# A change to a kernel

A Trainium2 kernel in raw Bass. Each change is traced through the code before it is run; then its result is given, and at the end why.

## The inputs

From the reference program:

~~~python
kernel_name = 'mk_gps_d4_gnn_r32_4ba3d9'
~~~

The reference program's inputs, by name, type and shape:

~~~text
x: float32 [3125, 256]
src: int32 [50000]
dst: int32 [50000]
edge_attr_128: float32 [50000, 128]
edge_type_2: int32 [50000]
L0_gnn_W1: float32 [256, 256]
L0_gnn_att_src1: float32 [4, 64]
L0_gnn_att_dst1: float32 [4, 64]
L0_gnn_b1: float32 [256]
L0_gnn_W2: float32 [256, 256]
L0_gnn_att_src2: float32 [4, 64]
L0_gnn_att_dst2: float32 [4, 64]
L0_gnn_b2: float32 [256]
L0_mix_Wq: float32 [256, 256]
L0_mix_bq: float32 [256]
L0_mix_Wk: float32 [256, 256]
L0_mix_bk: float32 [256]
L0_mix_Wv: float32 [256, 256]
L0_mix_bv: float32 [256]
L0_mix_Wfc: float32 [256, 256]
L0_mix_bfc: float32 [256]
L0_ffn_gate_w: float32 [256, 8]
L0_ffn_gate_b: float32 [8]
L0_ffn_W1: float32 [8, 256, 512]
L0_ffn_b1: float32 [8, 512]
L0_ffn_W2: float32 [8, 512, 256]
L0_ffn_b2: float32 [8, 256]
L1_gnn_W1: float32 [256, 256]
L1_gnn_W2: float32 [256, 256]
L1_mix_w_qkv: float32 [256, 768]
L1_mix_b_qkv: float32 [768]
L1_mix_kln_g: float32 [32]
L1_mix_kln_b: float32 [32]
L1_mix_vln_g: float32 [32]
L1_mix_vln_b: float32 [32]
L1_mix_w1: float32 [256, 256]
L1_mix_b1: float32 [256]
L1_mix_w2: float32 [256, 256]
L1_mix_b2: float32 [256]
L1_ffn_gate_w: float32 [256, 8]
L1_ffn_gate_b: float32 [8]
L1_ffn_w1: float32 [8, 256, 1024]
L1_ffn_b1: float32 [8, 1024]
L1_ffn_w2: float32 [8, 1024, 256]
L1_ffn_b2: float32 [8, 256]
L2_gnn_Wn: float32 [256, 256]
L2_gnn_bn: float32 [256]
L2_gnn_We: float32 [256, 128]
L2_gnn_be: float32 [256]
L2_gnn_attn: float32 [1, 1, 256]
L2_mix_W_qkv: float32 [256, 384]
L2_mix_W_out: float32 [128, 256]
L2_mix_b_out: float32 [256]
L2_ffn_gate_w: float32 [256, 16]
L2_ffn_gate_b: float32 [16]
L2_ffn_w1: float32 [16, 256, 512]
L2_ffn_b1: float32 [16, 512]
L2_ffn_w2: float32 [16, 512, 256]
L2_ffn_b2: float32 [16, 256]
L2_ffn_gamma: float32 [256]
L2_ffn_beta: float32 [256]
L3_gnn_Wk: float32 [2, 256, 256]
L3_gnn_Wq: float32 [2, 256, 256]
L3_gnn_Wv: float32 [2, 256, 256]
L3_gnn_Wa: float32 [2, 256, 256]
L3_gnn_Watt: float32 [2, 32, 2, 8, 8]
L3_gnn_Wmsg: float32 [2, 32, 2, 8, 8]
L3_gnn_pri: float32 [2, 32, 2]
L3_gnn_skip: float32 [2]
L3_mix_w_qkv: float32 [1536, 256]
L3_mix_w_out: float32 [256, 512]
L3_mix_b_out: float32 [256]
L3_ffn_router_w: float32 [8, 256]
L3_ffn_w1: float32 [8, 256, 256]
L3_ffn_b1: float32 [8, 256]
L3_ffn_w2: float32 [8, 256, 256]
L3_ffn_b2: float32 [8, 256]
~~~

## The kernel

This version passes the check below. Parts that the changes do not touch are left out, as marked.

~~~python
from contextlib import ExitStack
import concourse.bass as bass
from concourse import mybir
F32 = mybir.dt.float32
BF16 = mybir.dt.bfloat16
I32 = mybir.dt.int32
U32 = mybir.dt.uint32
ALU = mybir.AluOpType
ACT = mybir.ActivationFunctionType
AX = mybir.AxisListType
N, D, E = 3125, 256, 50000
P = 125
NT = N // P
# ... lines 14 to 50 left out
        self.nc, self.ins, self.out = nc, ins, out
        self.spent = []
    def dram(self, name, shape, dt=F32):
        return self.nc.dram_tensor(name, shape, dt, kind="Internal").ap()
class Phase:
    def __init__(self, core, name):
        self.core, self.nc, self.name = core, core.nc, name
# ... lines 58 to 69 left out
    def sb(self, name, shape, dt=F32):
        return self.ctx.enter_context(self.nc.sbuf_tensor(f"{self.name}_{name}", shape, dt))
    def psum(self, name, shape, dt=F32):
        return self.ctx.enter_context(self.nc.psum_tensor(f"{self.name}_{name}", shape, dt))
    def sem(self, name):
        self.sems.append(self.nc.alloc_semaphore(f"{self.name}_{name}"))
        return self.sems[-1]
# ... lines 77 to 79 left out
    core.ident = keep.sb("ident", [128, 128])
    core.ones = keep.sb("ones", [128, 128])
    core.tri = keep.sb("tri", [128, 128])
    core.low = keep.sb("low", [128, 128])
    core.iota = keep.sb("iota", [128, 128])
    core.iotap = keep.sb("iotap", [128, 1])
    core.minusp = keep.sb("minusp", [128, 1])
# ... lines 87 to 102 left out
def sort_edges(core, keep):
    ins = core.ins
    core.e_src = keep.sb("e_src", [128, TE], I32)
    core.e_srct = keep.sb("e_srct", [128, TE], I32)
    core.e_row = keep.sb("e_row", [128, TE])
    core.e_minusrow = keep.sb("e_minusrow", [128, TE])
    core.e_loc = keep.sb("e_loc", [128, TE])
    core.e_first = keep.sb("e_first", [128, TE])
    core.t_dst = keep.sb("t_dst", [104, 4])
    core.t_open = keep.sb("t_open", [104, 4])
    core.e_ee = keep.sb("e_ee", [128, TE])
    core.e_blk = keep.sb("e_blk", [1, TE], I32)
    core.locrow = core.dram("locrow", (TE * 128,))
    core.locrow16 = core.dram("locrow16", (TE * 128,), BF16)
    core.resets = core.dram("resets", (2, TE, 128))
    core.chain = core.dram("chain", (3, 2 * TE))
# ... lines 119 to 128 left out
    with Phase(core, "prep") as keep2:
        dstc = keep2.sb("dst", [128, EC])
# ... lines 131 to 302 left out
        with Phase(core, "place") as ph:
# ... lines 304 to 319 left out
            ee = ph.sb("ee", [128, 4, G])
# ... lines 321 to 340 left out
            def _(pe):
# ... lines 342 to 347 left out
                def look(g, b):
# ... lines 349 to 455 left out
    with Phase(core, "cols") as ph:
        R, J = 104, 4
# ... lines 458 to 475 left out
        loaded, cols, turned, rows, stored, windows = (ph.sem("loaded"), ph.sem("cols"), ph.sem("turned"), ph.sem("rows"),
                                                       ph.sem("stored"), ph.sem("windows"))
        made, back, flagged, flags_in, chained = (ph.sem("made"), ph.sem("back"), ph.sem("flagged"), ph.sem("flags_in"), ph.sem("chained"))
# ... lines 479 to 509 left out
        def _(pe):
# ... lines 511 to 513 left out
            mm.then_inc(turned, 1)
# ... lines 515 to 518 left out
            mm.then_inc(back, 1)
        @block.vector
        def _(v):
# ... lines 522 to 528 left out
            v.wait_ge(turned, 1)
            v.tensor_copy(drow[:, :, :], pt[:, :, :])
            v.drain()
            v.sem_inc(rows, 1)
# ... lines 533 to 576 left out
            v.wait_ge(back, 1)
            v.tensor_copy(core.e_row[:, :], pc[:, 0, 0:TE])
            v.tensor_scalar(core.e_minusrow[:, :], pc[:, 0, 0:TE], -1.0, None, ALU.mult)
            v.tensor_copy(core.e_first[:, :], pc[:, 1, 0:TE])
            v.tensor_copy(core.e_loc[:, :], pc[:, 2, 0:TE])
def blocks_of(core, engine, first, n):
    _, blks = core.nc.values_load_multi_w_load_instructions(
# ... lines 584 to 590 stand in the diff
    NM = 2 if kind == "hgt" else 4
    W = table.shape[1]
    F = D if kind == "hgt" else 0
    X = F + D
    WO = D + H + (H if kind == "gat" else 0)
    QT = 1 if kind == "ee" else CT // 4
    LT = BF16 if kind == "gat" else F32
    with Phase(core, name) as ph:
        ix = ph.sb("ix", [128, 2 * NB, CT], I32) if kind == "hgt" else None
# ... lines 600 to 604 left out
        top = ph.sb("top", [R, 2, 128])
# ... lines 606 to 608 left out
        rows = ph.psum("rows", [R, 512])
        back = ph.psum("back", [128, 512])
        backv = back[:, 0:R].rearrange("p (t h) -> p t h", h=H)
        if kind != "ee":
            hot = ph.sb("hot", [128, 2, CT * 128], LT)
            found = ph.psum("found", [128, 2, 512])
        if kind == "gat":
            sums = ph.sb("sums", [128, CT, H])
            parts = ph.sb("parts", [P, NT, H, 3], BF16)
# ... lines 618 to 623 stand in the diff
        s_mask = [ph.sem(f"mask{b}") for b in range(NM)]
        s_kept = [ph.sem(f"kept{b}") for b in range(4)]
        s_hot, s_found, s_prod, s_raw, s_rows, s_top, s_back, s_x, s_ex, s_msg, s_here, s_out, s_staged, s_added = (
            ph.sem(n) for n in ("hot", "found", "prod", "raw", "rows", "top", "back", "x", "ex", "msg", "here", "out", "staged", "added"))
        block = ph.block()
# ... lines 629 to 631 left out
        def _(gp):
            def indices(k, b):
                gp.tensor_copy(ix[:, b, :], idx[:, bass.ds(k * CT, CT)]).then_inc(s_ix, 1)
            def gather(k, b):
                if later(k, NB):
                    gp.wait_ge(s_out, CT * (k - NB + 1))
                gp.wait_ge(s_ix, k + 1)
                gp.nop(nofuse=True)
                for j in range(CT):
                    gp.indirect_dma_start(g[:, b % NB, j, 0:W], None, table,
                                          bass.IndirectOffsetOnAxis(ap=ix[:, b, j:j + 1].bitcast(U32), axis=0)).then_inc(s_g[b % NB], 16)
# ... lines 643 to 648 stand in the diff
                    for j in range(CT):
                        gp.indirect_dma_start(g[:, k % NB, j, 0:W], None, table,
# ... lines 651 to 656 stand in the diff
                    sp.nop(nofuse=True)
                for i in range(2):
                    sp.dma_start(masks[:, b % NM, i, :], core.resets[i, bass.ds(k * CT, CT), :].unsqueeze(1).to_broadcast([CT, H, 128])
                                 ).then_inc(s_mask[b % NM], 16)
            def load_locs(k, b):
# ... lines 662 to 664 left out
                sp.dma_start(hot[:, b % 2, :], (core.locrow16 if kind == "gat" else core.locrow)[bass.ds(k * CT * 128, CT * 128)].partition_broadcast(128)).then_inc(s_loc[b % 2], 16)
            def keep(h):
                def body(k, b):
                    sp.wait_ge(s_staged, CT * k + HT * (h + 1))
                    sp.dma_start(crow[bass.ds(k * CT + h * HT, HT), :].unsqueeze(0), stage[P:P + 1, b % 2, h * HT:h * HT + HT, 0:D + H]).then_inc(s_kept[h + 2 * (b % 2)], 16)
# ... lines 670 to 677 left out
        def _(pe):
# ... lines 679 to 703 left out
            def turn(k, b):
                pe.wait_ge(s_raw, k + 1)
                if later(k, 1):
                    pe.wait_ge(s_top, k)
                pe.transpose(rows[:, 0:128], raw[:, b % 2, :, :].rearrange("p t h -> p (t h)"), core.ident[:, :]).then_inc(s_rows, 1)
            def turn_back(k, b):
                pe.wait_ge(s_top, k + 1)
# ... lines 711 to 713 left out
                pe.transpose(back[:, 0:R], top[:, b % 2, :], core.ident[0:R, 0:R]).then_inc(s_back, 1)
            def total(h):
                def body(k, b):
                    if h == 0:
                        pe.wait_ge(s_here, QT * (k + 1))
                        if kind != "ee":
                            pe.wait_ge(s_msg, QT * (k + 1))
                    for t in range(h * HT, h * HT + HT):
                        if later(k, 1) or t >= 4:
# ... lines 723 to 728 stand in the diff
                piped(pe, NCH, [(1, turn), (2, total(0)), (1, turn_back), (0, find), (2, total(1))], NB)
            else:
                piped(pe, NCH, [(2, total(0)), (0, whose), (1, turn), (2, total(1)), (1, turn_back), (0, queries)], NB)
        @block.scalar
        def _(act):
            def one_hot(k, b):
                act.wait_ge(s_loc[b % 2], every(k, b, 2, 16))
                act.activation(hot[:, b % 2, :], hot[:, b % 2, :], ACT.Abs, bias=core.minusp[:, 0:1])
                act.drain()
                act.activation(hot[:, b % 2, :], hot[:, b % 2, :], ACT.Relu, bias=core.ones[:, 0:1], scale=-1.0).then_inc(s_hot, 1)
            def rows_here(k, b):
# ... lines 740 to 744 left out
                act.activation(here[:, b % 2, :, :], here[:, b % 2, :, :], ACT.Relu, bias=core.ones[:, 0:1], scale=-1.0).then_inc(s_here, 1)
            def exponent(k, b):
                act.wait_ge(s_x, k + 1)
                to = ex[:, b % 2, :].unsqueeze(2) if kind == "ee" else g[:, b, :, X:X + H]
                act.activation(to, x[:, b % 2, :, :], ACT.Exp).then_inc(s_ex, 1)
            def take(h):
                def body(k, b):
                    if later(k):
                        act.wait_ge(s_kept[h + 2 * (b % 2)], every(k, b, 2, 16) - 16 if isinstance(k, int) else 8 * (k - b % 2))
                        if kind == "hgt":
                            act.wait_ge(s_added, CT * (k - 2) + HT * (h + 1))
                    lo = 0 if kind == "hgt" else 96
                    for t in range(h * HT, h * HT + HT):
# ... lines 758 to 763 stand in the diff
                piped(act, NCH, [(3, take(0)), (3, take(1)), (2, exponent), (0, one_hot), (1, rows_here)], NB)
            else:
                piped(act, NCH, [(1, take(0)), (0, exponent), (1, take(1))], NB)
        @block.vector
        def _(v):
            if kind == "gat":
                v.tensor_copy(parts[:, :, :, 0], look)
                v.drain()
                v.tensor_tensor(left[:, 0, :, :], look, parts[:, :, :, 0], ALU.subtract)
                v.drain()
                v.tensor_copy(parts[:, :, :, 1], left[:, 0, :, :])
                v.drain()
# ... lines 776 to 782 stand in the diff
                if later(k):
                    v.wait_ge(s_back, k - 1)
                    v.wait_ge(s_x, k - 1)
                r = raw[:, b % 2, :, :]
                if kind == "gat":
                    v.wait_ge(s_found, k + 1)
                    v.tensor_reduce(sums[:, :, :], found[:, b % 2, 0:3 * R].rearrange("p (t h s) -> p t h s", h=H, s=3), AX.X, ALU.add)
                    v.drain()
                    v.tensor_tensor(sums[:, :, :], sums[:, :, :], g[:, b, :, D:D + H], ALU.add)
                    v.drain()
                    v.scalar_tensor_tensor(out=r, in0=sums[:, :, :], scalar=0.2, in1=sums[:, :, :], op0=ALU.mult, op1=ALU.max).then_inc(s_raw, 1)
# ... lines 794 to 798 left out
                else:
# ... lines 800 to 803 left out
                    v.tensor_reduce(r, g[:, b, :, 0:D].rearrange("p t (h d) -> p t h d", h=H), AX.X, ALU.add).then_inc(s_raw, 1)
            def scan(k, b):
                v.wait_ge(s_rows, k + 1)
                v.wait_ge(s_mask[b % NM], every(k, b, NM, 32))
                if later(k):
                    v.wait_ge(s_back, k - 1)
                v.tensor_tensor_scan(fwd[:, :], masks[:, b % NM, 0, :], rows[:, 0:128], -BIG, ALU.add, ALU.max)
            def scan_back(k, b):
                v.drain()
                v.tensor_tensor_scan(top[:, b % 2, ::-1], masks[:, b % NM, 1, ::-1], fwd[:, ::-1], -BIG, ALU.add, ALU.max).then_inc(s_top, 1)
# ... lines 814 to 833 left out
            def less(k, b):
                v.wait_ge(s_back, k + 1)
# ... lines 836 to 839 left out
                v.tensor_tensor(x[:, b % 2, :, :], raw[:, b % 2, :, :], backv, ALU.subtract).then_inc(s_x, 1)
                v.tensor_copy(refs[:, :, bass.ds(k, 1)].rearrange("r s o -> r (s o)"), top[:, b % 2, 0:128:127])
            def weigh(q):
                def body(k, b):
# ... lines 844 to 846 left out
                    v.tensor_tensor(m, m, g[:, b, 4 * q:4 * q + 4, X:X + H].unsqueeze(3).to_broadcast([128, 4, H, D // H]), ALU.mult).then_inc(s_msg, 1)
                return body
            blks = [None] * CT
            def add(t):
                def body(k, b):
# ... lines 852 to 858 left out
                    v.tensor_tensor(slot, slot, stage[0:P, b % 2, t, :] if kind == "hgt" else out[0:P, t % 4, 0:WO], ALU.add).then_inc(s_added, 1)
# ... lines 860 to 869 left out
def edge_join(core, name, H, CT, acc, refs, crow, tops):
    NCH, R, J = TE // CT, CT * H, 4
    WA = D + 2 * H
    WC = WA + (H + 1 if tops else 0)
    with Phase(core, name) as ph:
# ... lines 875 to 887 left out
        loaded, parts_in, sel, scaled, fac_ready, turned, hot_s, out_s, joined = (
# ... lines 889 to 1004 left out
def normalize(core, name, src, dst, G=1, gain=None):
    C = src.shape[2]
    W = C // G
    with Phase(core, name) as ph:
# ... lines 1009 to 1013 left out
        TQ = 5 if C <= 512 else 1
        sq = ph.sb("sq", [P, 2, TQ, C])
        less, squared, taken = ph.sem("less"), ph.sem("squared"), ph.sem("taken")
# ... lines 1017 to 1067 left out
def project(core, name, src, w, M, use, bias=None, table=None):
    mode, dst = use
    cuts = [(c, min(c + 512, M)) for c in range(0, M, 512)]
    with Phase(core, name) as ph:
        rows = ph.sb("rows", [P, 4, D])
# ... lines 1073 to 1076 left out
            dst = ph.sb("passing", [P, 4, M])
        s_stored = [ph.sem(f"stored{b}") for b in range(4)]
        s_rows, s_turn, s_xt, s_mm, s_used = ph.sem("rows"), ph.sem("turned"), ph.sem("xt"), ph.sem("mm"), ph.sem("used")
# ... lines 1080 to 1171 left out
    H = C // n
# ... lines 1173 to 1189 left out
def gat(core, name, g, th, x=None, onward=None):
    H, CT = 4, 8
    crow = core.dram(f"{name}_crow", (TE, D + H))
    with Phase(core, name) as ph:
        acc = ph.sb("acc", [P, NT, D + 2 * H])
        refs = ph.sb("refs", [CT * H, 2, TE // CT])
# ... lines 1196 to 1198 left out
def gat_tail(core, name, H, acc, g, x, onward):
    a_s, a_d = g[:, :, D:D + H], g[:, :, D + H:D + 2 * H]
    den, top = acc[:, :, D:D + H], acc[:, :, D + H:D + 2 * H]
    HC, M = D // H, D + 2 * H
# ... lines 1203 to 1207 left out
        s_greatest, s_exp, s_factor, s_scaled, s_sum, s_e, s_y = (
            ph.sem(n) for n in ("greatest", "exp", "factor", "scaled", "sum", "e", "y"))
# ... lines 1210 to 1314 left out
def gram(core, name, kv, K, left, right, out, sums=None):
    C = K // 128
    W = kv.shape[2]
    with Phase(core, name) as ph:
        st = ph.sb("st", [P, 4, W])
        acc = ph.psum("acc", [128, 512])
        ones = ph.psum("ones", [128, 512])
        s_st, s_mm, s_all = ph.sem("st"), ph.sem("mm"), ph.sem("all")
# ... lines 1323 to 1348 left out
def normed_gram(core, name, src, w, K, W, g):
    C, G, Y = K // 128, 2 * K // W, 6
    cuts = [(c, c + 512) for c in range(0, 2 * K, 512)]
    with Phase(core, name) as ph:
# ... lines 1353 to 1359 left out
        kv = ph.psum("kv", [P, 2, len(cuts), 512])
        acc = ph.psum("acc", [128, 512])
        s_w, s_turn, s_xt, s_mm, s_y, s_sq, s_ve, s_sd, s_ln, s_gram = (
# ... lines 1363 to 1441 left out
def head_mask(core, name, mask, W, scale):
    B = 128 // W
    with Phase(core, name) as ph:
# ... lines 1445 to 1449 left out
        def _(gp):
            gp.memset(a[:, :], scale).then_inc(s, 1)
            gp.wait_ge(s, 1)
            gp.affine_select(out=b[:, :].rearrange("p (b w) -> p b w", b=B), in_=a[:, :].rearrange("p (b w) -> p b w", b=B),
                             compare_op=ALU.is_ge, fill=0.0, base=0, pattern=[[-W, B], [0, W]], channel_multiplier=1).then_inc(s, 1)
            gp.wait_ge(s, 2)
            gp.affine_select(out=mask[:, :].rearrange("p (b w) -> p b w", b=B), in_=b[:, :].rearrange("p (b w) -> p b w", b=B),
                             compare_op=ALU.is_ge, fill=0.0, base=W - 1, pattern=[[W, B], [0, W]], channel_multiplier=-1)
def chain(core, name, steps):
    with Phase(core, name) as ph:
        acc = ph.psum("acc", [128, 512])
        mm_s, out_s = ph.sem("mm"), ph.sem("out")
# ... lines 1462 to 1484 left out
def column_softmax(core, name, kv, W):
    with Phase(core, name) as ph:
        top = ph.sb("top", [P, W])
        one = ph.sb("one", [W, 1])
        wide = ph.sb("wide", [W, P])
        low = ph.sb("low", [P, W])
        pa = ph.psum("pa", [128, 512])
        pb = ph.psum("pb", [128, 512])
        s_v, s_p = ph.sem("v"), ph.sem("p")
        block = ph.block()
        @block.tensor
        def _(pe):
            pe.wait_ge(s_v, 1)
            pe.transpose(pa[0:W, 0:P], top[:, :], core.ident[0:P, 0:P]).then_inc(s_p, 1)
            pe.wait_ge(s_v, 2)
            pe.transpose(pb[0:P, 0:W], wide[:, :], core.ident[0:W, 0:W]).then_inc(s_p, 1)
        @block.vector
        def _(v):
            v.tensor_reduce(top[:, :], kv[:, :, 0:W].rearrange("p t d -> p d t"), AX.X, ALU.max).then_inc(s_v, 1)
            v.wait_ge(s_p, 1)
            v.tensor_reduce(one[:, :], pa[0:W, 0:P], AX.X, ALU.max)
            v.drain()
            v.tensor_scalar(wide[:, :], core.ones[0:W, 0:P], one[:, :], None, ALU.mult).then_inc(s_v, 1)
            v.wait_ge(s_p, 2)
            v.tensor_copy(low[:, :], pb[0:P, 0:W])
            v.drain()
            v.tensor_tensor(kv[:, :, 0:W], kv[:, :, 0:W], low[:, :].unsqueeze(1).to_broadcast([P, NT, W]), ALU.subtract)
            v.drain()
    on_scalar(core, f"{name}_exp", lambda act: act.activation(kv[:, :, 0:W], kv[:, :, 0:W], ACT.Exp))
def linear_mix(core, hold, name, src, K, W, scale, kv_w, q_t, out_w, kv_b=None, q_b=None, out_b=None, prepare=None, sums=False, normed=False):
    C = K // 128
    a, cvec = hold
    with Phase(core, f"{name}_kvs") as pk:
        g = pk.sb("g", [128, C, 128])
        m2 = pk.sb("m2", [128, C, D])
        mask = pk.sb("mask", [128, 128])
        qt = pk.sb("qt", [128, C, D])
        sm = pk.sb("sm", [128, 1]) if sums else None
# ... lines 1523 to 1532 left out
        if out_w is not None:
            wo = pk.sb("wo", [128, C, D])
# ... lines 1535 to 1539 left out
        else:
            with Phase(core, f"{name}_kv") as pv:
                kv = pv.sb("kv", [P, NT, 2 * K])
# ... lines 1543 to 1552 left out
        def masked(v):
# ... lines 1554 to 1563 left out
        on_vector(core, f"{name}_masked", masked)
        steps = []
        if out_w is not None:
            steps += [(m2[:, c, :], rsm[:, 0:1] if sums else None, [(g[:, c, :], wo[:, c, :])], None) for c in range(C)]
        steps += [(a[:, i, :], None, [(qt[:, c, 128 * i:128 * i + 128], m2[:, c, :]) for c in range(C)], None) for i in range(2)]
        if q_b is not None:
            steps.append((cvec[:, :], None, [(bqs[:, c, :], m2[:, c, :]) for c in range(C)], bo[:, :] if out_b is not None else None))
        chain(core, f"{name}_chain", steps)
    return {"mix": (a, cvec if (q_b is not None or out_b is not None) else None)}
# ... lines 1573 to 1579 stand in the diff
    kept_xt = onward.get("xt") if wide else None
    passing = onward.get("passing", 0) if wide else 0
    of, s_of = xn if norm else x, None
    mixed = part["acc"] if part else xn
    B0, B1 = (1, 1) if part and wide else (2, 2)
    last_on_vector = onward.get("last") if wide else None
    gain = fetch.get("gain") if fetch else None
    finite = fetch.get("finite") if fetch else False
    TOP = fetch["TOP"] if fetch else 0
    NB = 8
    with Phase(core, name) as ph:
# ... lines 1591 to 1594 left out
        s_eps, s_load, s_x, s_var, s_sd, s_xn = (ph.sem(n) for n in ("eps", "load", "x", "var", "sd", "xn"))
        s_turn, s_xt, s_mm, s_take, s_out = (ph.sem(n) for n in ("turn", "xt", "mm", "take", "out"))
        s_of = s_xn if norm else s_x
        s_half, s_even, s_shift = ph.sem("half"), ph.sem("even"), ph.sem("shift")
        if part:
            HH = part["H"]
            s_back = [ph.sem(f"back{b}") for b in range(4)]
            back = ph.sb("back", [P, 4, D]) if part.get("back") is not None else None
        if mix:
            a, cvec = mix
# ... lines 1605 to 1608 left out
        if passing:
            rows = ph.sb("rows", [P, 4, passing])
        s_store = [ph.sem(f"store{b}") for b in range(4)] if table is not None else []
        if fetch:
            y = ph.sb("y", [P, NB, TOP, D])
            s_in = [ph.sem(f"in{b}") for b in range(NB)]
# ... lines 1615 to 1619 left out
        if wide:
            xt1 = kept_xt if kept_xt is not None else ph.sb("xt1", [128, 2, 2, P])
            pt1 = ph.psum("pt1", [128, 2, 512])
            out1 = ph.psum("out1", [P, B1, len(cuts), 512])
            w, dst = onward["w"], onward["dst"]
# ... lines 1625 to 1631 left out
        def _(sp):
# ... lines 1633 to 1638 left out
            for i in range(NT + 5):
                t = i
                if t < NT and part and back is not None:
                    if t >= 4:
                        sp.wait_ge(s_x, t - 3)
                    sp.dma_start(back[0:PA, t % 4, :], part["back"][P * t:P * t + PA, :]).then_inc(s_back[t % 4], 16)
                    sp.dma_start(back[PA:P, t % 4, :], part["back"][P * t + PA:P * t + P, :]).then_inc(s_back[t % 4], 16)
# ... lines 1646 to 1649 left out
                if t < NT and keep is not None:
                    sp.wait_ge(s_xn, t + 1)
                    sp.dma_start(keep[0][P * t:P * t + PA, :], xn[0:PA, t, :]).then_inc(keep[1], 16)
                    sp.dma_start(keep[0][P * t + PA:P * t + P, :], xn[PA:P, t, :]).then_inc(keep[1], 16)
                t = i - 5
                if t >= 0 and table is not None:
                    sp.wait_ge(s_take, t + 1)
                    if passing > 512:
                        sp.wait_ge(s_half, t + 1)
                    made = rows[:, t % 4, :] if passing else dst[:, t, 0:table.shape[1]]
                    sp.dma_start(table[P * t:P * t + PA, :], made[0:PA]).then_inc(s_store[t % 4], 16)
                    sp.dma_start(table[P * t + PA:P * t + P, :], made[PA:P]).then_inc(s_store[t % 4], 16)
# ... lines 1662 to 1666 left out
        if fetch:
            @block.gpsimd
            def _(gp):
                for t in range(NT):
                    if t >= NB:
                        gp.wait_ge(s_x, t - NB + 1)
                    for k in range(TOP):
                        gp.indirect_dma_start(y[:, t % NB, k, :], None, fetch["ty"],
                                              bass.IndirectOffsetOnAxis(ap=fetch["pos"][:, t, k:k + 1].bitcast(U32), axis=0)).then_inc(s_in[t % NB], 16)
        if mix or wide:
            @block.tensor
            def _(pe):
                for i in range(NT + 5):
# ... lines 1680 to 1697 left out
                    if wide and 0 <= t < NT:
# ... lines 1699 to 1704 left out
                        if square is not None:
                            for k in range(2):
                                pe.matmul(p_square[:, k, 0:D], of[:, t, 128 * k:128 * k + 128], of[:, t, :],
                                          start=t == 0, stop=t == NT - 1, skip_group_check=True)
                                mm = pe.matmul(p_square[:, k, D:D + 1], of[:, t, 128 * k:128 * k + 128], core.ones[0:P, 0:1],
                                               start=False, stop=t == NT - 1, skip_group_check=True)
                            mm.then_inc(s_square, 1)
                    t = i - 5
                    if wide and t >= 0:
                        if t == 0 and loads:
                            pe.wait_ge(s_load, 16 * len(loads))
# ... lines 1716 to 1722 stand in the diff
                                mm = pe.matmul(out1[:, t % B1, n, 0:d - c], xt_of(t)[:, k, :], w[:, k, c:d], start=k == 0, stop=k == 1)
                        mm.then_inc(s_mm, 1)
        @block.scalar
        def _(act):
            if norm:
                act.wait_ge(s_eps, 1)
            for i in range(NT + 6):
                t = i
                if mix and t < NT:
# ... lines 1732 to 1734 left out
                    act.copy(xt0[:, t % 2, :, :].rearrange("p k c -> p (k c)"), pt0[:, t % B0, 0:2 * P]).then_inc(s_xt0, 1)
                if gain is not None and t < NT:
                    act.wait_ge(s_var0, t + 1)
                    act.activation(sd[:, 0, t:t + 1], mv[:, 0, t, 1:2], ACT.Sqrt, bias=eps[:, 0:1]).then_inc(s_sd0, 1)
                t = i - 2
                if norm and 0 <= t < NT:
                    act.wait_ge(s_var, t + 1)
                    act.activation(sd[:, 1, t:t + 1], mv[:, 1, t, 1:2], ACT.Sqrt, bias=eps[:, 0:1]).then_inc(s_sd, 1)
                t = i - 3
                if norm and 0 <= t < NT:
                    act.wait_ge(s_shift, t + 1)
                    act.activation(xn[:, t, :], x[:, t, :], ACT.Identity, bias=mv[:, 1, t, 0:1], scale=sd[:, 1, t:t + 1]).then_inc(s_xn, 1)
                t = i - 4
                if wide and 0 <= t < NT:
                    act.wait_ge(s_turn, t + 1)
                    if t >= 2 and kept_xt is None:
                        act.wait_ge(s_mm, t - 1)
                    act.copy(xt_of(t).rearrange("p k c -> p (k c)"), pt1[:, t % 2, 0:2 * P]).then_inc(s_xt, 1)
                t = i - 6
                if passing > 512 and t >= 0:
                    act.wait_ge(s_mm, t + 1)
# ... lines 1756 to 1761 stand in the diff
            if finite:
                for i, val in enumerate((0.0, 1e4, -1e4)):
                    v.memset(lims[:, i:i + 1], val)
            v.drain()
            v.sem_inc(s_eps, 1)
            def fetched(t):
                v.wait_ge(s_in[t % NB], 16 * TOP * (t // NB + 1))
# ... lines 1769 to 1817 left out
            for i in range(NT + 6):
# ... lines 1819 to 1825 left out
                if 0 <= t < NT:
                    if part:
                        v.wait_ge(s_mm0, t + 1)
                        o = v.scalar_tensor_tensor(out=x[:, t, :], in0=part["old"][:, t, :], scalar=part["rest"], in1=out0[:, t % 2, 0:D], op0=ALU.mult, op1=ALU.add)
                        if back is not None:
                            v.wait_ge(s_back[t % 4], 32 * (t // 4 + 1))
# ... lines 1832 to 1851 left out
                if norm and 0 <= t < NT:
                    v.wait_ge(s_sd, t + 1)
                    v.reciprocal(sd[:, 1, t:t + 1], sd[:, 1, t:t + 1])
# ... lines 1855 to 1857 left out
                t = i - 6
                if wide and t >= 0:
                    v.wait_ge(s_mm, t + 1)
                    if t == 0 and loads:
                        v.wait_ge(s_load, 16 * len(loads))
# ... lines 1863 to 1869 stand in the diff
                            o = v.tensor_tensor(dst[:, t, c:d], out1[:, t % B1, n, 0:d - c], bias[:, c:d], ALU.add)
                        else:
                            o = v.tensor_copy(dst[:, t, c:d], out1[:, t % B1, n, 0:d - c])
                    if len(cuts) > 1 or passing:
                        v.drain()
# ... lines 1875 to 1884 left out
def moe(core, name, settle, fetch, TOP, NE, F, gate_w, gate_b, w1, b1, w2, b2, func, weigh, capacity=None):
    nc, ins = core.nc, core.ins
# ... lines 1887 to 1890 left out
    with Phase(core, name) as ph:
# ... lines 1892 to 1896 left out
        with Phase(core, f"{name}_route") as pr:
# ... lines 1898 to 1903 left out
            before = pr.sb("before", [P, NT + 1, NE])
# ... lines 1905 to 1916 left out
            with Phase(core, f"{name}_gate") as pg:
                gw = pg.sb("gw", [128, 2, NE])
                gb = pg.sb("gb", [P, NE]) if gate_b is not None else None
                loads = [(gw[:, :, :], gate_w.rearrange("(k p) m -> p k m", p=128))]
# ... lines 1921 to 1980 left out
            with Phase(core, f"{name}_rank") as pk:
                pa = pk.psum("pa", [P, 512])
                pb = pk.psum("pb", [P, 512])
                s_mm, s_io = pk.sem("mm"), pk.sem("io")
# ... lines 1985 to 2040 left out
            with Phase(core, f"{name}_invert") as pk:
                NQ, TQ = 5, NT // 5
                low = pk.sb("low", [P, NQ, TQ * TOP, 128], BF16)
# ... lines 2044 to 2048 left out
                s_hot, s_mm = pk.sem("hot"), pk.sem("mm")
# ... lines 2050 to 2184 left out
    a, cvec = hold
    with Phase(core, name) as ph:
        mask = ph.sb("mask", [128, 128])
# ... lines 2188 to 2191 left out
        m2 = ph.sb("m2", [128, 2, D])
# ... lines 2193 to 2199 left out
        s_row, s_rows, s_t, s_ts, s_g, s_gs, s_m, s_ms, s_a = (
            ph.sem(n) for n in ("row", "rows", "t", "ts", "g", "gs", "m", "ms", "a"))
# ... lines 2202 to 2263 left out
def layer0(core, hold, x, xn, s_first):
    ins = core.ins
    with Phase(core, "l0") as ph:
# ... lines 2267 to 2270 left out
        with Phase(core, "l0_mixer") as pm:
# ... lines 2272 to 2278 left out
            with Phase(core, "l0_folds") as pf:
# ... lines 2280 to 2282 left out
                s_in, s_folded, s_cols = pf.sem("in"), pf.sem("folded"), pf.sem("cols")
# ... lines 2284 to 2326 left out
        after = core.dram("l0_gat2_th", (N, D + 4))
# ... lines 2328 to 2331 left out
    ins = core.ins
    moe(core, "f0_moe", settle, fetch, 2, 8, 512, ins["L0_ffn_gate_w"], ins["L0_ffn_gate_b"], ins["L0_ffn_W1"], ins["L0_ffn_b1"],
        ins["L0_ffn_W2"], ins["L0_ffn_b2"], ACT.Gelu, "probs")
def open_layer1(core, hold):
    ins = core.ins
# ... lines 2337 to 2339 left out
         "mask": hold.sb("mask", [128, 128]), "table": core.dram("l1_table", (N, D))}
# ... lines 2341 to 2345 left out
    loads = [(wp[:, :, 0:D], ins["L1_gnn_W2T"].rearrange("(k p) m -> p k m", p=128)),
# ... lines 2347 to 2366 left out
def layer1(core, x, xn, o):
    nc = core.nc
    acc, table = o["acc"], o["table"]
    xt, wkv, bkv, gain, qt, bq, w1, w2, b1, b2, mask = (o[n] for n in ("xt", "wkv", "bkv", "gain", "qt", "bq", "w1", "w2", "b1", "b2", "mask"))
    with Phase(core, "l1_edges") as pe_:
# ... lines 2372 to 2379 left out
        m2 = pe_.sb("m2", [128, 2, D])
        a = pe_.sb("a", [128, 2, D])
        cvec = pe_.sb("cvec", [128, 2])
# ... lines 2383 to 2388 left out
        s_kv, s_y, s_sq, s_ve, s_sd, s_ln, s_gram, s_gm, s_a, s_av = (
            pe_.sem(n) for n in ("kv", "y", "sq", "ve", "sd", "ln", "gram", "gm", "a", "av"))
# ... lines 2391 to 2485 left out
        def _(v):
# ... lines 2487 to 2500 left out
            for i in range(NG + 2):
# ... lines 2502 to 2505 left out
                if i - 1 in kv_at:
                    t = kv_at[i - 1]
                    v.wait_ge(s_kv, t + 1)
                    if t >= 4:
                        v.wait_ge(s_gram, t - 3)
# ... lines 2511 to 2529 left out
                if i == CHAIN:
                    v.memset(m2[:, :, :], 0.0)
                    v.wait_ge(s_gram, NT)
# ... lines 2533 to 2539 left out
                if i == CHAIN + 2:
                    v.wait_ge(s_a, 1)
# ... lines 2542 to 2561 left out
            v.drain()
def layer1_ffn(core, settle, fetch):
    ins = core.ins
    moe(core, "f1_moe", settle, lambda f: fetch({"finite": True, **f}), 1, 8, 1024, ins["L1_ffn_gate_w"], ins["L1_ffn_gate_b"], ins["L1_ffn_w1"],
        ins["L1_ffn_b1"], ins["L1_ffn_w2"], ins["L1_ffn_b2"], ACT.Relu, "probs", capacity=-(-5 * N // 4 // 8) if (5 * N) % 32 == 0 else 5 * N // 32 + 1)
# ... lines 2567 to 2583 stand in the diff
    CT = 8
    crow = core.dram("l2_crow", (TE, D + 1))
# ... lines 2586 to 2592 stand in the diff
            v.drain()
            v.reciprocal(hs[:, :, :], hs[:, :, :])
            v.drain()
            v.tensor_tensor(acc[:, :, 0:D], acc[:, :, 0:D], hs[:, :, :].to_broadcast([P, NT, D]), ALU.mult)
# ... lines 2597 to 2604 stand in the diff
        gain = ph.sb("gain", [P, 2, D])
        gain_loads = [(gain[:, 0, :], ins["L2_ffn_gamma"].partition_broadcast(P)), (gain[:, 1, :], ins["L2_ffn_beta"].partition_broadcast(P))]
        moe(core, "f2_moe", settle, lambda f: fetch({"gain": gain, "gain_loads": gain_loads, **f}), 2, 16, 512, ins["L2_ffn_gate_w"], ins["L2_ffn_gate_b"],
            ins["L2_ffn_w1"], ins["L2_ffn_b1"], ins["L2_ffn_w2"], ins["L2_ffn_b2"], ACT.Relu, "top logits")
def open_layer3(core, hold):
    ins = core.ins
    o = {"w": [hold.sb(f"w{l}", [128, 2, 5 * D]) for l in range(2)], "wa": [hold.sb(f"wa{l}", [128, 2, D]) for l in range(2)],
         "alpha": hold.sb("alpha", [128, 2, 2]), "q": hold.sb("q", [P, NT, D]), "kept": core.dram("l3_x", (N, D)),
         "table": [core.dram(f"l3_tkm{l}", (N, 4 * D)) for l in range(2)]}
    w, wa, alpha = o["w"], o["wa"], o["alpha"]
    with Phase(core, "l3_mats") as pm:
# ... lines 2616 to 2631 left out
        with Phase(core, "l3_hot") as p2:
            block = p2.block()
            @block.gpsimd
            def _(gp):
                gp.affine_select(out=hot[:, :].rearrange("h (b w) -> h b w", w=8), in_=core.ones[0:16, :].rearrange("h (b w) -> h b w", w=8),
                                 compare_op=ALU.is_equal, fill=0.0, base=0, pattern=[[-1, 16], [0, 8]], channel_multiplier=1)
# ... lines 2638 to 2640 left out
        with Phase(core, "l3_prod") as p3:
            acc = p3.psum("acc", [128, 8, 512])
            s_bd, s_mm = p3.sem("bd"), p3.sem("mm")
            block = p3.block()
            @block.vector
            def _(v):
# ... lines 2647 to 2662 left out
                for n in range(0, 8, 2):
                    v.wait_ge(s_mm, n + 1)
# ... lines 2665 to 2667 left out
            def _(pe):
                pe.wait_ge(s_bd, 1)
                for n in range(8):
# ... lines 2671 to 2674 left out
                    mm.then_inc(s_mm, 1)
            @block.scalar
            def _(act):
                for n in range(1, 8, 2):
                    act.wait_ge(s_mm, n + 1)
# ... lines 2680 to 2683 left out
def hgt(core, name, l, x, xn, o):
    H, CT = 32, 4
    table, crow = o["table"][l], core.dram(f"{name}_crow", (TE, D + H))
    with Phase(core, name) as ph:
        best = ph.sb("best", [P, NT, H])
        acc = ph.sb("acc", [P, NT, D + H])
        refs = ph.sb("refs", [CT * H, 2, TE // CT])
# ... lines 2691 to 2694 left out
        onward = {"w": o["w"][1], "M": 5 * D, "passing": 4 * D, "dst": o["q"], "table": o["table"][1], "loads": []} if l == 0 else None
        renew(core, f"{name}_out", x, xn, mix=(o["wa"][l], None), part=part, norm=False, onward=onward)
def layer3(core, hold, x, xn, o):
    ins = core.ins
    for l in range(2):
        hgt(core, f"l3_hgt{l}", l, x, xn, o)
    return linear_mix(core, hold, "l3_mix", xn, 512, 64, 1.0 / N, ins["L3_mix_kv"], ins["L3_mix_Wq"], ins["L3_mix_WoutT"],
                      out_b=ins["L3_mix_b_out"], normed=True)
def layer3_ffn(core, settle, fetch):
    ins = core.ins
# ... lines 2705 to 2707 left out
def build(nc, ins, out, layers=LAYERS, x_in=None):
    core = Core(nc, ins, out)
    last = len(layers)
    with Phase(core, "keep") as keep:
        x = keep.sb("x", [P, NT, D])
        xn = keep.sb("xn", [P, NT, D])
# ... lines 2714 to 2722 left out
        hold = keep.sb("mix_a", [128, 2, D]), keep.sb("mix_c", [P, D])
# ... lines 2724 to 2727 left out
        def fetch(name, done, opened=None):
# ... lines 2729 to 2808 left out
    arrays, ins = {}, {}
    for name, a in lay_out(inputs).items():
        arrays[f"in_{name}"] = a
        ins[name] = nc.dram_tensor(f"in_{name}", a.shape, mybir.dt.from_np(a.dtype), kind="ExternalInput").ap()
# ... lines 2813 to 2815 left out
~~~

## The check

Each version is built for the chip and then run in the instruction-level simulator with its race detector on. The run must end, and the outputs must be finite and agree with the reference within bounds. A version can fail by a data race, a semaphore race, a deadlock, NaN or inf, wrong values, a read of memory that it has not written, or a refusal by the build. The simulator fills memory that was never written with NaN and refuses most reads of bytes that still belong to an earlier tile.

## Change 1, to the kernel above

~~~diff
--- before.py
+++ after.py
@@ -584,7 +584,7 @@
         core.e_blk[0:1, bass.ds(first, n)], engines=[engine], min_val=0, max_val=NT - 1,
         skip_runtime_bounds_check_because="sort_edges counts the blocks up, from 0 to at most NT - 1")
     return blks
-def edge_pass(core, name, kind, H, CT, acc, refs, crow, table, idx, look=None):
+def edge_pass(core, name, kind, H, CT, acc, refs, crow, table, idx, look=None, early=None):
     nc = core.nc
     NCH, R, HT = TE // CT, CT * H, CT // 2
     NB = 8 if kind == "ee" else 4
@@ -618,6 +618,7 @@
             left = ph.sb("left", [P, 2, NT, H])
         if kind == "ee":
             ex = ph.sb("ex", [128, 2, CT])
+        mixing = early(ph) if early is not None else None
         s_ix, s_parts = ph.sem("ix"), ph.sem("parts")
         s_g = [ph.sem(f"g{b}") for b in range(NB)]
         s_loc = [ph.sem(f"loc{b}") for b in range(2)]
@@ -643,6 +644,8 @@
             if kind == "hgt":
                 piped(gp, NCH, [(0, indices), (1, gather)], 2 * NB)
             else:
+                if mixing is not None:
+                    mixing["pool"](gp)
                 for k in range(NCH):
                     if k >= NB:
                         gp.wait_ge(s_out, CT * (k - NB + 1))
@@ -651,6 +654,8 @@
                                               bass.IndirectOffsetOnAxis(ap=idx[:, k * CT + j:k * CT + j + 1].bitcast(U32), axis=0)).then_inc(s_g[k % NB], 16)
         @block.sync
         def _(sp):
+            if mixing is not None:
+                mixing["sync"](sp)
             def load_masks(k, b):
                 if later(k, NM):
                     sp.wait_ge(s_top, k - NM + 1)
@@ -723,6 +728,8 @@
                             pe.wait_ge(s_staged if kind == "hgt" else s_added, CT * k + t - 3)
                         pe.matmul(out[:, t % 4, 0:WO], here[:, b % 2, t, :], g[:, b, t, F:F + WO], start=True, stop=True).then_inc(s_out, 1)
                 return body
+            if mixing is not None:
+                mixing["tensor"](pe)
             if kind == "ee":
                 piped(pe, NCH, [(0, turn), (0, turn_back), (1, total(0)), (1, total(1))], NB)
             elif kind == "gat":
@@ -758,6 +765,8 @@
                         act.wait_ge(s_out, CT * k + t + 1)
                         act.copy(stage[lo:P + 1, b % 2, t, :], out[lo:P + 1, t % 4, 0:WO]).then_inc(s_staged, 1)
                 return body
+            if mixing is not None:
+                mixing["act"](act)
             if kind == "gat":
                 piped(act, NCH, [(3, take(0)), (2, exponent), (3, take(1)), (0, one_hot)], NB)
             elif kind == "hgt":
@@ -776,7 +785,11 @@
                 v.tensor_tensor(left[:, 1, :, :], left[:, 0, :, :], parts[:, :, :, 1], ALU.subtract)
                 v.drain()
                 v.tensor_copy(parts[:, :, :, 2], left[:, 1, :, :]).then_inc(s_parts, 1)
+            if mixing is not None:
+                mixing["vector"](v)
             v.memset(acc[:, :, 0:WO], 0.0)
+            if mixing is not None:
+                mixing["vector_last"](v)
             v.drain()
             def score(k, b):
                 v.wait_ge(s_g[b], every(k, b, NB, 16 * CT))
@@ -1573,7 +1586,8 @@
 def renew(core, name, x, xn, mix=None, part=None, fetch=None, norm=True, onward=None, keep=None, out=None, square=None):
     wide = onward is not None
     M = onward["M"] if wide else 0
-    cuts = [(c, min(c + 512, M)) for c in range(0, M, 512)]
+    beside = onward.get("beside", False) if wide else False
+    cuts = [(0, onward["passing"]), (onward["passing"], M)] if beside else [(c, min(c + 512, M)) for c in range(0, M, 512)]
     loads = onward["loads"] if wide else []
     bias = onward.get("bias") if wide else None
     table = onward.get("table") if wide else None
@@ -1716,7 +1730,7 @@
                         pe.wait_ge(s_xt, t + 1)
                         if t >= B1:
                             pe.wait_ge(s_take, t - B1 + 1)
-                            if passing > 512:
+                            if passing > 512 or beside:
                                 pe.wait_ge(s_half, t - B1 + 1)
                         for n, (c, d) in enumerate(cuts):
                             for k in range(2):
@@ -1756,6 +1770,9 @@
                     if t >= 4:
                         act.wait_ge(s_store[t % 4], 32 * (t // 4))
                     act.copy(rows[:, t % 4, 512:passing], out1[:, t % B1, 1, 0:passing - 512]).then_inc(s_half, 1)
+                if beside and t >= 0:
+                    act.wait_ge(s_mm, t + 1)
+                    act.copy(dst[:, t, 0:M - passing], out1[:, t % B1, 1, 0:M - passing]).then_inc(s_half, 1)
         @block.vector
         def _(v):
             v.memset(eps[:, :], 1e-5)
@@ -1863,7 +1880,11 @@
                     if passing:
                         if t >= 4:
                             v.wait_ge(s_store[t % 4], 32 * (t // 4))
-                        v.tensor_copy(rows[:, t % 4, 0:min(passing, 512)], out1[:, t % B1, 0, 0:min(passing, 512)])
+                        if beside:
+                            v.tensor_tensor(rows[:, t % 4, :], out1[:, t % B1, 0, 0:passing], bias[:, 0:passing], ALU.add)
+                        else:
+                            v.tensor_copy(rows[:, t % 4, 0:min(passing, 512)], out1[:, t % B1, 0, 0:min(passing, 512)])
+                    if passing and not beside:
                         o = v.tensor_copy(dst[:, t, :], out1[:, t % B1, passing // 512, passing % 512:passing % 512 + M - passing])
                     for n, (c, d) in enumerate(cuts if not passing else []):
                         if bias is not None:
@@ -2567,17 +2588,93 @@
 def open_layer2(core, hold):
     ins = core.ins
     o = {"acc": hold.sb("acc", [P, NT, D + 2]), "table": core.dram("l2_table", (N, D + 2))}
-    w = hold.sb("w", [128, 2, D + 2])
+    w = hold.sb("w", [128, 2, 2 * D + 2])
     b = hold.sb("b", [P, D + 2])
     def count_column(v):
         v.memset(w[:, :, D:D + 1], 0.0)
         v.memset(b[:, D:D + 1], 1.0)
     on_vector(core, "l2_one", count_column)
     move(core, "l2_w_in", [(w[:, :, 0:D], ins["L2_gnn_WnT"].rearrange("(k p) m -> p k m", p=128)),
+                           (w[:, :, D + 2:2 * D + 2], ins["L2_mix_kv"].rearrange("(k p) m -> p k m", p=128)),
                            (b[:, 0:D], ins["L2_gnn_bn"].partition_broadcast(P))])
     attended(core, hold, "l2_att", w, b, 1, D + 1, ins["L2_gnn_attn"].rearrange("a b c -> (a b c)"))
-    o["onward"] = {"w": w, "M": D + 2, "bias": b, "dst": o["acc"], "table": o["table"], "loads": []}
+    o["onward"] = {"w": w, "M": 2 * D + 2, "passing": D + 2, "beside": True, "bias": b, "dst": o["acc"], "table": o["table"], "loads": []}
     return o
+def soft_mix(core, ph, hold, kv, x, scale, q_t, out_w, out_b):
+    W = 128
+    a, cvec = hold
+    top = ph.sb("mx_top", [P, W])
+    one = ph.sb("mx_one", [W, 1])
+    wide = ph.sb("mx_wide", [W, P])
+    low = ph.sb("mx_low", [P, W])
+    sm = ph.sb("mx_sm", [W, 1])
+    half = ph.sb("mx_half", [128, W])
+    mask = ph.sb("mx_mask", [128, W])
+    gr = ph.sb("mx_gr", [128, W])
+    m2 = ph.sb("mx_m2", [128, D])
+    qt = ph.sb("mx_qt", [128, D])
+    wo = ph.sb("mx_wo", [128, D])
+    pa = ph.psum("mx_pa", [128, 512])
+    pb = ph.psum("mx_pb", [128, 512])
+    s_in, s_bias, s_half, s_mask = ph.sem("mx_in"), ph.sem("mx_bias"), ph.sem("mx_half"), ph.sem("mx_mask")
+    s_top, s_turned, s_wide, s_back, s_less, s_exp = (ph.sem(f"mx_{n}") for n in ("top", "turned", "wide", "back", "less", "exp"))
+    s_gram, s_masked, s_second, s_m2, s_third, s_a = (ph.sem(f"mx_{n}") for n in ("gram", "masked", "second", "m2", "third", "a"))
+    def on_sync(sp):
+        sp.dma_start(qt[:, :], q_t).then_inc(s_in, 16)
+        sp.dma_start(wo[:, :], out_w).then_inc(s_in, 16)
+        sp.dma_start(cvec[:, :], out_b.partition_broadcast(P)).then_inc(s_bias, 16)
+    def on_pool(gp):
+        B = W // 32
+        gp.memset(half[:, :], scale).then_inc(s_half, 1)
+        gp.wait_ge(s_half, 1)
+        gp.affine_select(out=gr[:, :].rearrange("p (b w) -> p b w", b=B), in_=half[:, :].rearrange("p (b w) -> p b w", b=B),
+                         compare_op=ALU.is_ge, fill=0.0, base=0, pattern=[[-32, B], [0, 32]], channel_multiplier=1).then_inc(s_half, 1)
+        gp.wait_ge(s_half, 2)
+        gp.affine_select(out=mask[:, :].rearrange("p (b w) -> p b w", b=B), in_=gr[:, :].rearrange("p (b w) -> p b w", b=B),
+                         compare_op=ALU.is_ge, fill=0.0, base=31, pattern=[[32, B], [0, 32]], channel_multiplier=-1).then_inc(s_mask, 1)
+    def on_tensor(pe):
+        pe.wait_ge(s_top, 1)
+        pe.transpose(pa[0:W, 0:P], top[:, :], core.ident[0:P, 0:P]).then_inc(s_turned, 1)
+        pe.wait_ge(s_wide, 1)
+        pe.transpose(pb[0:P, 0:W], wide[:, :], core.ident[0:W, 0:W]).then_inc(s_back, 1)
+        pe.wait_ge(s_less, 1)
+        pe.wait_ge(s_exp, 1)
+        for t in range(NT):
+            pe.matmul(pa[:, 0:W], kv[:, t, W:2 * W], kv[:, t, 0:W], start=t == 0, stop=t == NT - 1, skip_group_check=True)
+            mm = pe.matmul(pb[:, 0:1], kv[:, t, 0:W], core.ones[0:P, 0:1], start=t == 0, stop=t == NT - 1, skip_group_check=True)
+        mm.then_inc(s_gram, 1)
+        pe.wait_ge(s_masked, 1)
+        pe.wait_ge(s_in, 32)
+        pe.matmul(pa[:, 0:D], gr[:, :], wo[:, :], start=True, stop=True).then_inc(s_second, 1)
+        pe.wait_ge(s_m2, 1)
+        for i in range(2):
+            mm = pe.matmul(pb[:, D * i:D * i + D], qt[:, 128 * i:128 * i + 128], m2[:, :], start=True, stop=True)
+        mm.then_inc(s_third, 1)
+    def on_act(act):
+        act.wait_ge(s_less, 1)
+        act.activation(kv[:, :, 0:W], kv[:, :, 0:W], ACT.Exp).then_inc(s_exp, 1)
+        act.wait_ge(s_third, 1)
+        act.copy(a[:, :, :], pb[:, :].rearrange("p (i d) -> p i d", i=2)).then_inc(s_a, 1)
+    def on_vector_first(v):
+        v.tensor_reduce(top[:, :], kv[:, :, 0:W].rearrange("p t d -> p d t"), AX.X, ALU.max).then_inc(s_top, 1)
+        v.wait_ge(s_turned, 1)
+        v.tensor_reduce(one[:, :], pa[0:W, 0:P], AX.X, ALU.max)
+        v.drain()
+        v.tensor_scalar(wide[:, :], core.ones[0:W, 0:P], one[:, :], None, ALU.mult).then_inc(s_wide, 1)
+        v.wait_ge(s_back, 1)
+        v.tensor_copy(low[:, :], pb[0:P, 0:W])
+        v.drain()
+        v.tensor_tensor(kv[:, :, 0:W], kv[:, :, 0:W], low[:, :].unsqueeze(1).to_broadcast([P, NT, W]), ALU.subtract).then_inc(s_less, 1)
+        v.wait_ge(s_bias, 16)
+        v.tensor_tensor(x[:, :, :], x[:, :, :], cvec[:, :].unsqueeze(1).to_broadcast([P, NT, D]), ALU.add)
+        v.wait_ge(s_gram, 1)
+        v.wait_ge(s_mask, 1)
+        v.tensor_tensor(gr[:, :], pa[:, 0:W], mask[:, :], ALU.mult).then_inc(s_masked, 1)
+        v.reciprocal(sm[:, :], pb[0:W, 0:1])
+    def on_vector_last(v):
+        v.wait_ge(s_second, 1)
+        v.tensor_scalar(m2[:, :], pa[:, 0:D], sm[:, 0:1], None, ALU.mult).then_inc(s_m2, 1)
+    return {"sync": on_sync, "pool": on_pool, "tensor": on_tensor, "act": on_act, "vector": on_vector_first, "vector_last": on_vector_last, "done": s_a}
 def layer2(core, hold, x, xn, o):
     ins = core.ins
     acc, table = o["acc"], o["table"]
@@ -2586,7 +2683,8 @@
     with Phase(core, "l2_gnn") as ph:
         refs = ph.sb("refs", [CT, 2, TE // CT])
         hs = ph.sb("hs", [P, NT, 1])
-        edge_pass(core, "l2_ep", "ee", 1, CT, acc, refs, crow, table, core.e_src)
+        edge_pass(core, "l2_ep", "ee", 1, CT, acc, refs, crow, table, core.e_src,
+                  early=lambda pe_: soft_mix(core, pe_, hold, acc, x, 32.0 ** -0.5, ins["L2_mix_WqT"], ins["L2_mix_W_out"], ins["L2_mix_b_out"]))
         edge_join(core, "l2_ej", 1, CT, acc, refs, crow, False)
         def finish(v):
             v.tensor_scalar(hs[:, :, :], acc[:, :, D:D + 1], 1e-16, None, ALU.add)
@@ -2597,8 +2695,7 @@
             v.drain()
             v.scalar_tensor_tensor(out=x[:, :, :], in0=acc[:, :, 0:D], scalar=0.0, in1=x[:, :, :], op0=ALU.max, op1=ALU.add)
         on_vector(core, "l2_finish", finish)
-    return linear_mix(core, hold, "l2_mix", xn, 128, 32, 32.0 ** -0.5, ins["L2_mix_kv"], ins["L2_mix_WqT"], ins["L2_mix_W_out"],
-                      out_b=ins["L2_mix_b_out"], prepare=lambda kv: column_softmax(core, "l2_soft", kv, 128), sums=True)
+    return {"mix": (hold[0], None)}
 def layer2_ffn(core, settle, fetch):
     ins = core.ins
     with Phase(core, "f2") as ph:
~~~

### Trace

1. Hunks in order.
 - `edge_pass` gains `early`, and `mixing = early(ph)` allocates extra buffers, two PSUM tensors and semaphores.
 - The pool, sync, tensor, act and vector programs each get a prologue. The vector one surrounds `v.memset(acc[:, :, 0:WO], 0.0)`.
 - `renew` gains `beside`, with cuts (0, 258) and (258, 514). PE also waits on `s_half`, ACT copies cut 1 into `dst[:, t, 0:256]`, and DVE adds the bias into `rows`.
 - `open_layer2` widens `w` to 514 columns, loads `L2_mix_kv`, and sets `passing` to 258.
 - `soft_mix` is new. `layer2` drops `linear_mix` and returns `(hold[0], None)`.

2. Is the widened projection legal? `w[:, k, 0:258]` and `w[:, k, 258:514]` are both at most 512 columns, and each output sits in its own 2 KiB bank of `out1[P, B1, 2, 512]`. With `wide` and no `part`, B1 = 2, so `out1` is 4 banks and `pt1` is 2. If `mix` were also present, its banks would matter. The layer 2 opening appears to follow an expert phase that uses `fetch`; the call is left out, so no overflow is shown.

3. Can `out1` be overwritten early? At t = 0 and 1 there is no wait. At t = 2 PE needs `s_take >= 1` and `s_half >= 1`; at t = 24 it needs 23 of each. ACT increments `s_half` once per t after `wait_ge(s_mm, t + 1)`. DVE reads bank n = 0 and ACT reads n = 1, so they do not collide. The lines that increment `s_take` after the drain are left out. ACT makes `s_xt` for t at i = t+4, before its i = t+6 wait, so no cycle appears.

4. Are table rows right? `rows[:, t % 4, :]` is 258 wide, gets the full bias, and is reused at t = 4 only after `s_store[0] >= 32`. The table is (N, 258). Column D is weight 0 plus bias 1. SP's omission of `s_half` is harmless, because ACT writes only `dst`, which the table DMA does not read when `passing` is set. `dst` is `acc`, 258 wide, and columns 0..255 are written for all 25 t. Whether `attended` depends on the width of `w` is in left out lines.

5. Space in the edge phase. For "ee", `rows` and `back` take 2 banks, and the four-way `out` is left out but is indexed `t % 4`. If it takes 4 banks, `mx_pa` and `mx_pb` reach 8 exactly. SBUF growth from `soft_mix`'s buffers is about 6 KiB; no total can be formed.

6. Pool masks: `half` is filled (`s_half` 1), `gr` is selected (2), then `mask` is selected and `s_mask` becomes 1. The waits 1 and 2 match. These match `head_mask` with W = 32 and B = 4. DVE overwrites `gr` only after `wait_ge(s_mask, 1)`, when Pool's read of `gr` is complete. Only SBUF is touched, so GpSimd is legal here.

7. Softmax chain. DVE writes `top`, and PE transposes [125,128] into `pa[0:128, 0:125]`. DVE reduces to `one`, drains, and makes `wide` [128,125]. PE transposes this into `pb[0:125, 0:128]`. DVE copies `low`, drains, and subtracts, with `s_less`. ACT applies Exp after `s_less`. PE waits on both `s_less` and `s_exp`, so reusing `pa` and `pb` is ordered behind the DVE reads.

8. Does the algebra agree? `pa[i,j]` = Σ v[n,i]·k[n,j]. Masked `gr` used as the stationary operand gives Σ_i gr[i,j]·wo[i,d], indexed by k column j. `pb[j,0]` sums the exponentials of column j, so its reciprocal is the right row scale. Then `pb[:, 256*i:256*i+256]` = qtᵀ·m2, copied to `a[:, i, :]`. The two halves fill one bank and neither accumulates. The accumulating groups in `pa` and `pb` use separate banks, each with `start=t == 0`.

9. Is `kv` erased early? `memset(acc)` follows `v.wait_ge(s_gram, 1)`, incremented by the last matmul at t = 24. The Trainium skill's TensorE page says matmuls complete in program order, so all PE reads are over. ACT's Exp precedes them through `s_exp`. The memset is safe.

10. Is the bias moved correctly? `cvec` is loaded with `s_bias` 16, and `x` gets it once after that wait. The returned cvec is None, so it is not added again. `x` is otherwise touched by `finish`, in a later phase. Order of addition differs only by rounding.

11. Cycle check: ACT waits `s_third`, from PE after `s_m2`; DVE raises `s_m2` after `s_second`; PE raises `s_second` after `s_masked` and `s_in >= 32`. `s_masked` needs `s_gram` and `s_mask`. SP and Pool issue their parts first and wait on nothing from the pipeline. No cycle closes.

12. Now the neighbours on DVE near the end:
`v.tensor_tensor(gr[:, :], pa[:, 0:W], mask[:, :], ALU.mult).then_inc(s_masked, 1)`
`v.reciprocal(sm[:, :], pb[0:W, 0:1])`
`v.memset(acc[:, :, 0:WO], 0.0)`
`v.wait_ge(s_second, 1)`
`v.tensor_scalar(m2[:, :], pa[:, 0:D], sm[:, 0:1], None, ALU.mult)`
Which event orders the write of `sm` before its read as a scalar operand? The reciprocal has no increment. `s_second` descends from `s_masked`, which belongs to the instruction before the reciprocal. No `drain` stands between them; the first printed one comes after the `tensor_scalar`. The Trainium skill's VectorE page says the implicit pipeline flush does not make a same-engine read-after-write safe, and names a [P,1] scalar operand as read stale. It also says that one intervening DVE op removes the effect on silicon; the memset, of 25·257 = 6425 elements, is such an op. So the value on hardware is probably right, but no semaphore or drain supplies an ordering edge.

13. Do other dependent pairs here have an edge? `one` to `wide` and `low` to the subtract both have drains, and the scan pair in the passing code starts with `v.drain()`. `m2` reaches PE by `s_m2`, and `gr` by `s_masked`. The reciprocal's read of `pb` precedes PE's third write through the later `s_m2`, on a strict FIFO engine. Only `sm` lacks an edge.

14. Weighing: arithmetic, counts and banks close as far as they are printed. The outstanding fault is the unordered write and read of `mx_sm`, present on every schedule. A detector that asks for a semaphore or drain between dependent DVE instructions would report it, whatever the memset does in time. The forecast is a data race on `mx_sm`, with some chance that the intervening memset is accepted as enough.

Verdict before the run: it fails with a data race (chance of passing: 36 in 100).

### Result

The version failed with a data race.

~~~text
RaceCondition: Single-core race (core 0)
READ(l2_ep_mx_sm) without proper synchronization with prior op WRITE(l2_ep_mx_sm) which is DVE instruction #6538, but this READ is only synchronized with DVE instructions through #6537.
Prior Instruction I-34582 : DVE Reciprocal out=[dt.float32@l2_ep_mx_sm_set:[[1, 128], [1, 1]]] in=[dt.float32@l2_ep_mx_pb_set:[[512, 128], [1, 1]]] 
Current Instruction I-34585 : DVE TensorScalarPtr wait:S[l2_ep_mx_second]>=1 out=[dt.float32@l2_ep_mx_m2_set:[[256, 128], [1, 256]]] in=[dt.float32@l2_ep_mx_pa_set:[[512, 128], [1, 256]], dt.float32@l2_ep_mx_sm_set:[[1, 128], [1, 1]]] op0=AluOpType.mult reverse0=False op1=AluOpType.bypass reverse1=False apply_transpose=False is_tensor_scalar_addr=False is_scalar_tensor_tensor=False is_tensor_tensor_scan=False negate_second_output=False  update:S[l2_ep_mx_m2]++1
~~~

## Trying a fix

Step 12 found it: the Reciprocal I-34582, DVE #6538, writes `l2_ep_mx_sm`, and I-34585 reads it. Its wait on `s_second` descends from `s_masked`, one instruction earlier, #6537. A drain directly after the reciprocal supplies the missing edge.

~~~diff
--- before.py
+++ after.py
@@ -2672,4 +2672,5 @@
         v.tensor_tensor(gr[:, :], pa[:, 0:W], mask[:, :], ALU.mult).then_inc(s_masked, 1)
         v.reciprocal(sm[:, :], pb[0:W, 0:1])
+        v.drain()
     def on_vector_last(v):
         v.wait_ge(s_second, 1)
~~~

The drain completes the write of `sm` before `on_vector_last` can read it. It changes no semaphore count and no allocation, and the matmul that raises `s_second` does not wait on it, so no cycle is added. The other dependent DVE pairs in `soft_mix` already have drains. The remaining risk is a later fault that this race hid, in the rest of layer 2 or in the renewal without `cvec`. The printed code shows none. Chance of passing: 84 in 100.

The patched version passed the check.

The run confirms that a drain after the reciprocal closes the race and that no second fault was hidden behind it in the simulator; the patched version was not run on a chip. The patch cures the fault and keeps the whole change. A drain in `on_vector_last`, before the `tensor_scalar`, would supply the same edge; that placement was not run.

## Why change 1 failed

The deciding rule is that a dependent read on the same DVE needs a semaphore or drain covering its writer. The check enforces it, and the Trainium skill's VectorE page says the implicit DRAIN does not make same-engine read-after-write safe. Before the change, `masked` and `chain` ran in separate phases, and that boundary likely ordered the row scale; the lines that would show it are left out.

On a chip harm is unlikely: that page measured a stale `[P,1]` scalar between consecutive operations and says one intervening DVE operation removes it. The 6425-element memset intervenes. That points to a checker-only objection; the chip case is not run, and the measurement is no general guarantee.

The trace in hindsight. The forecast was right. Steps 12 and 14 decided it and hold: the first found the pair without an edge, the second chose it as the fault to expect. The result settles the doubt whether the memset counts as ordering for the detector: it does not. The pass of the patched version removes for the simulator the doubts on PSUM banks, space and `attended`. Steps 2, 3, 4 and 5 rested partly on left-out lines, for the opening call, the `s_take` increment, `attended` and the size of `out`.

To carry over. When separate phases are fused into per-engine prologues, check each DVE result read later on DVE for a drain or a wait that covers its own writer. A semaphore chain started by the instruction just before that writer does not cover it.
